# A change to a kernel

A Trainium2 kernel in raw Bass. Each change is traced through the code before it is run; then its result is given, and at the end why.

## The inputs

From the reference program:

~~~python
kernel_name = 'mk_macaron_d1_jaxref_r4_ecbefa'
_drawn_inputs = setup_inputs
def setup_inputs(seed: int=0):
    np.random.seed(seed)
    _w = jnp.asarray
    def _L0_attn_setup():
        import jax, jax.numpy as jnp
        import numpy as np
        EPS = 1.1920929e-07
        def _rms(x):
            return x * jax.lax.rsqrt(jnp.mean(x * x, axis=-1, keepdims=True) + EPS)
        key = jax.random.key(seed)
        k0, k1, k2, k3 = jax.random.split(key, 4)
        B, S, D, DFF = (4, 512, 512, 2048)
        x = jax.random.normal(k0, (B, S, D), dtype=jnp.float32)
        w_qkv = jax.random.normal(k1, (3 * D, D), dtype=jnp.float32) * 0.02
        w_swiglu = jax.random.normal(k2, (2 * DFF, D), dtype=jnp.float32) * 0.02
        w_out = jax.random.normal(k3, (D, DFF), dtype=jnp.float32) * 0.02
        return {'x': x, 'w_qkv': w_qkv, 'w_swiglu': w_swiglu, 'w_out': w_out}
    _L0_attn_in = _L0_attn_setup()
    def _L0_ffn_setup():
        import jax, jax.numpy as jnp
        import numpy as np
        K = 2
        SCALING = 16.0 / 16.0
        key = jax.random.key(seed)
        ks = jax.random.split(key, 7)
        B, T, D, O, E, R = (2, 1024, 512, 512, 8, 16)
        return {'x': jax.random.normal(ks[0], (B, T, D), dtype=jnp.float32), 'W': jax.random.normal(ks[1], (O, D), dtype=jnp.float32) * (1.0 / np.sqrt(D)), 'b': jax.random.normal(ks[2], (O,), dtype=jnp.float32) * 0.02, 'lora_A': jax.random.normal(ks[3], (E, R, D), dtype=jnp.float32) * (1.0 / np.sqrt(D)), 'lora_B': jax.random.normal(ks[4], (E, O, R), dtype=jnp.float32) * 0.02, 'gate_w': jax.random.normal(ks[5], (E, D), dtype=jnp.float32) * 0.02, 'gate_b': jax.random.normal(ks[6], (E,), dtype=jnp.float32) * 0.02}
    _L0_ffn_in = _L0_ffn_setup()
    _d = {'L0_attn_x': _L0_attn_in['x'], 'L0_attn_w_qkv': _L0_attn_in['w_qkv'], 'L0_attn_w_swiglu': _L0_attn_in['w_swiglu'], 'L0_attn_w_out': _L0_attn_in['w_out'], 'L0_ffn_W': _L0_ffn_in['W'], 'L0_ffn_b': _L0_ffn_in['b'], 'L0_ffn_lora_A': _L0_ffn_in['lora_A'], 'L0_ffn_lora_B': _L0_ffn_in['lora_B'], 'L0_ffn_gate_w': _L0_ffn_in['gate_w'], 'L0_ffn_gate_b': _L0_ffn_in['gate_b']}
    _x0 = _d['L0_attn_x']
    _d['L0_attn_x'] = jax.random.normal(jax.random.fold_in(jax.random.key(seed), 1), (4, 1024, 512), dtype=_x0.dtype)
    del _x0
    return _d
def setup_inputs(seed=0):
    import zlib
    import numpy as np
    out = dict(_drawn_inputs(seed))
    spreads = {}
    factors = {'L0_attn_w_qkv': 8.0,
     'L0_attn_w_swiglu': 8.0,
     'L0_attn_w_out': 8.0,
     'L0_ffn_b': 4.645,
     'L0_ffn_gate_b': 23.551}
    for name, (base, spread) in spreads.items():
        noise = np.random.default_rng([zlib.crc32(name.encode()), seed]).standard_normal(out[name].shape)
        drawn = base * np.exp(spread * noise) if base else spread * noise
        out[name] = jnp.asarray(drawn.astype(out[name].dtype))
    for name, factor in factors.items():
        out[name] = (out[name] * factor).astype(out[name].dtype)
    return out
~~~

## The kernel

This version passes the check below. Parts that the changes do not touch are left out, as marked.

~~~python
from contextlib import ExitStack
import numpy as np
import concourse.bass as bass
from concourse import mybir
from concourse.alu_op_type import AluOpType as ALU
F32 = mybir.dt.float32
F32R = mybir.dt.float32r
U32 = mybir.dt.uint32
ACT = mybir.ActivationFunctionType
P = 128
D = 512
KT = D // P
# ... lines 13 to 15 left out
DFF = 2048
NF = DFF // P
TOKENS = 4096
SEQ = 1024
CHUNK = 512
TPC = CHUNK // P
NCH = TOKENS // CHUNK
CPS = SEQ // CHUNK
LN_EPS = 1e-5
RMS_EPS = 1.1920929e-07
SUM_EPS = 1e-6
O_AG = 0
O_B = O_AG + KT * AG
O_W = O_B + D
O_K = O_W + KT * D
O_V = O_K + KT * D
O_Q = O_V + KT * D
RES = O_Q + KT * D
PIECES = 8
PIECE = RES // PIECES
assert PIECE * PIECES == RES and PIECES % 2 == 0
# ... lines 37 to 64 stand in the diff
            return ctx.enter_context(nc.sbuf_tensor(name, shape, dt))
        def bank(name):
            return ctx.enter_context(nc.psum_tensor(name, [P, 512], F32))
        def sem(name):
            return ctx.enter_context(nc.semaphore(name))
        res_hi, res_lo = sb("res_hi", [P, RES], F32R), sb("res_lo", [P, RES], F32R)
        raw = [sb(f"raw{i}", [P, REC]) for i in range(2)]
        rec_hi = [sb(f"rec_hi{i}", [P, REC], F32R) for i in range(2)]
        rec_lo = [sb(f"rec_lo{i}", [P, REC], F32R) for i in range(2)]
        bias_raw = sb("bias_raw", [P, D])
# ... lines 75 to 78 left out
        x0 = [sb(f"x0_{i}", [P, D]) for i in range(2)]
        x1 = sb("x1", [P, D])
        skip = [[sb(f"skip{p}_{t}", [P, D]) for t in range(TPC)] for p in range(2)]
        y_hi = [sb(f"y_hi{p}", [P, KT, CHUNK], F32R) for p in range(2)]
        y_lo = [sb(f"y_lo{p}", [P, KT, CHUNK], F32R) for p in range(2)]
        w_tok, wv_tok, eq_tok = sb("w_tok", [P, D]), sb("wv_tok", [P, D]), sb("eq_tok", [P, D])
        cum_w, cum_wv, yf = sb("cum_w", [P, D]), sb("cum_wv", [P, D]), sb("yf", [P, D])
        carry_w, carry_wv = sb("carry_w", [P, KT]), sb("carry_wv", [P, KT])
# ... lines 87 to 89 left out
        norm = {k: sb(f"norm{k}", [P, D]) for k in (1, 2, 3)}
        xt_hi = {k: sb(f"xt_hi{k}", [P, D], F32R) for k in (1, 2, 3)}
        xt_lo = {k: sb(f"xt_lo{k}", [P, D], F32R) for k in (1, 2, 3)}
        bn6 = {k: sb(f"bn6_{k}", [P, 6]) for k in (1, 2, 3)}
        mv = {k: sb(f"mv{k}", [P, 2]) for k in (1, 2, 3)}
        ve = {k: sb(f"ve{k}", [P, 2]) for k in (1, 2, 3)}
        rs = {k: sb(f"rs{k}", [P, 2]) for k in (1, 2, 3)}
# ... lines 97 to 107 left out
        gt_hi = {k: sb(f"gt_hi{k}", [P, P], F32R) for k in (1, 3)}
        gt_lo = {k: sb(f"gt_lo{k}", [P, P], F32R) for k in (1, 3)}
        qk_sum = {k: sb(f"{k}_sum", [P, 1]) for k in "kq"}
        qk_ms = {k: sb(f"{k}_ms", [P, 1]) for k in "kq"}
        qk_r = {k: sb(f"{k}_r", [P, 1]) for k in "kq"}
        q_neg = sb("q_neg", [P, 1])
# ... lines 114 to 121 stand in the diff
            "rec_hi_ready", "rec_lo_ready",
            "stats1", "stats2", "stats3", "rstd1", "rstd2", "rstd3", "norm1", "norm2", "norm3",
            "t1_done", "t2_done", "t3_done", "xt_hi1", "xt_hi2", "xt_hi3", "xt_lo1", "xt_lo2", "xt_lo3",
            "ag1_done", "ag3_done", "top1", "top3", "ex1", "ex3", "gated1", "gated3",
            "tg1_done", "tg3_done", "gt_hi1", "gt_hi3", "gt_lo1", "gt_lo3", "wb1_done", "wb3_done",
            "resid1", "resid3", "skip_ready", "x1_ready", "x3_ready",
            "k_done", "k_sum", "k_scale", "w_ready", "v_done", "wv_ready", "q_done", "q_sum", "q_scale",
            "eq_ready", "tw_done", "twv_done", "te_done", "cumw_ready", "cumwv_ready", "den_ready",
# ... lines 130 to 132 left out
            "ln1_order", "ln2_order", "ln3_order", "gate1_order", "gate3_order", "sum_order", "y_order",
# ... lines 134 to 136 left out
        raw_loaded = [sem("raw0_loaded"), sem("raw1_loaded")]
        x_loaded = [sem("x0_loaded"), sem("x1_loaded")]
        out_stored = [sem(f"out_stored{t}") for t in range(TPC)]
        def after(eng, name, count):
            if not (isinstance(count, int) and count <= 0):
                eng.wait_ge(S[name], count)
        def apart(eng):
            eng.nop(nofuse=True)
        class Order:
            def __init__(self, eng, name, per, n):
                self.eng, self.sem, self.per, self.n, self.done = eng, S[name], per, n, 0
            def __call__(self, ins):
                ins.then_inc(self.sem, 1)
                self.done += 1
                assert self.done <= self.per
                self.eng.wait_ge(self.sem, self.n * self.per + self.done)
            def end(self):
                assert self.done == self.per, (self.done, self.per)
        def f32(ap):
            return ap.bitcast(F32)
        def sp_load_record(sp, f, ring):
            sp.dma_start(raw[ring][:, :], stream[f % NF]).then_inc(raw_loaded[ring], 16)
        def sp_item(sp, name, f, t, c, last):
            j, m = c + 1, 4 * (c - 1) + t
            if name == "gate" and not (last and f == NF - 1):
                after(sp, "rec_hi_ready", 3 * (NF * c + f + 1))
                after(sp, "rec_lo_ready", 3 * (NF * c + f + 1))
                sp_load_record(sp, f + 2, f % 2)
            elif name == "T1":
                sp_load_x(sp, 4 * j + t, t)
            elif name == "WB3":
                sp_store(sp, m, t, (c - 1) if isinstance(c, int) else None, PAR[0])
        def sp_load_x(sp, n, t):
            after(sp, "x1_ready", n)
            sp.dma_start(x0[(t + 1) % 2][:, :], x[bass.ds((n + 1) * P, P), :]).then_inc(x_loaded[(t + 1) % 2], 16)
        PAR = [0]
        def sp_store(sp, m, t, _, par):
            after(sp, "x3_ready", m + 1)
            sp.dma_start(out[bass.ds(m * P, P), :], skip[par][t][:, :]).then_inc(out_stored[t], 16)
# ... lines 176 to 179 left out
        def pe_transpose4(pe, b, src):
            for kt in range(KT):
                last = pe.transpose(b[:, kt * P:(kt + 1) * P], src[:, kt * P:(kt + 1) * P], ident)
            return last
        def pe_from_x(pe, k, acc, o, width, stop=True):
            for kt in range(KT):
                a, b = o + kt * width, o + (kt + 1) * width
                cols = slice(kt * P, (kt + 1) * P)
                last = mm3(pe, acc, xt_hi[k][:, cols], xt_lo[k][:, cols], res_hi[:, a:b], res_lo[:, a:b],
                           kt == 0, stop and kt == KT - 1)
            return last
        def res_need(end):
            return -(-end // PIECE)
        def pe_item(pe, name, f, t, c, par):
            n, m, F = 4 * (c + 1) + t, 4 * (c - 1) + t, NF * c + f
            ring = f % 2
            if name == "gate":
# ... lines 197 to 200 left out
                for kt in range(KT):
                    cols = slice(kt * P, (kt + 1) * P)
                    last = mm3(pe, bank_g[:, :], rec_hi[ring][:, cols], rec_lo[ring][:, cols],
                               y_hi[par][:, kt, :], y_lo[par][:, kt, :], kt == 0, kt == KT - 1)
                last.then_inc(S["g_done"], 1)
            elif name == "up":
                after(pe, "rec_lo_ready", 3 * F + 2)
                for kt in range(KT):
                    cols = slice(D + kt * P, D + (kt + 1) * P)
                    last = mm3(pe, bank_u[:, :], rec_hi[ring][:, cols], rec_lo[ring][:, cols],
                               y_hi[par][:, kt, :], y_lo[par][:, kt, :], kt == 0, kt == KT - 1)
                last.then_inc(S["u_done"], 1)
            elif name in ("out_a", "out_b"):
                if name == "out_a":
                    after(pe, "rec_lo_ready", 3 * F + 3)
                    after(pe, "hlo_ready", F)
                    if f == 1:
                        after(pe, "x2_ready", 4 * c)
                for t2 in ((0, 1) if name == "out_a" else (2, 3)):
                    cols = slice(t2 * P, (t2 + 1) * P)
                    last = mm3(pe, bank_o[t2][:, :], h_hi[1 - ring][:, cols], h_lo[1 - ring][:, cols],
# ... lines 222 to 234 stand in the diff
                pe_transpose4(pe, b, norm[1]).then_inc(S["t1_done"], 1)
            elif name == "AG1":
                pe.wait_ge(S["res_lo_ready"], res_need(O_B))
                after(pe, "xt_lo1", n + 1)
                pe_from_x(pe, 1, b[:, 0:AG], O_AG, AG).then_inc(S["ag1_done"], 1)
            elif name == "TG1":
                after(pe, "gated1", n + 1)
                pe.transpose(b[:, 0:P], gated[1][:, :], ident).then_inc(S["tg1_done"], 1)
            elif name == "WB1":
                pe.wait_ge(S["res_lo_ready"], res_need(O_K))
                after(pe, "gt_lo1", n + 1)
                pe_from_x(pe, 1, b[:, :], O_W, D, stop=False)
                mm3(pe, b[:, :], gt_hi[1][:, :], gt_lo[1][:, :], res_hi[:, O_B:O_W], res_lo[:, O_B:O_W],
                    False, True).then_inc(S["wb1_done"], 1)
            elif name == "T2":
                after(pe, "norm2", n + 1)
                pe_transpose4(pe, b, norm[2]).then_inc(S["t2_done"], 1)
# ... lines 252 to 257 stand in the diff
                after(pe, "den_ready", n)
                if not (isinstance(m, int) and m < 0):
                    after(pe, "gt_lo3", m + 1)
                pe_from_x(pe, 2, b[:, :], O_V, D).then_inc(S["v_done"], 1)
            elif name == "Q":
                pe.wait_ge(S["res_lo_ready"], PIECES)
                after(pe, "w_ready", n + 1)
                pe_from_x(pe, 2, b[:, :], O_Q, D).then_inc(S["q_done"], 1)
            elif name == "TW":
                after(pe, "wv_ready", n + 1)
                pe_transpose4(pe, b, w_tok).then_inc(S["tw_done"], 1)
            elif name == "TWV":
                after(pe, "eq_ready", n + 1)
                pe_transpose4(pe, b, wv_tok).then_inc(S["twv_done"], 1)
            elif name == "TE":
                after(pe, "cumw_ready", n + 1)
                pe_transpose4(pe, b, eq_tok).then_inc(S["te_done"], 1)
# ... lines 275 to 281 stand in the diff
                after(pe, "x3_ready", m)
                after(pe, "norm3", m + 1)
                pe_transpose4(pe, b, norm[3]).then_inc(S["t3_done"], 1)
            elif name == "AG3":
                after(pe, "xt_lo3", m + 1)
                pe_from_x(pe, 3, b[:, 0:AG], O_AG, AG).then_inc(S["ag3_done"], 1)
            elif name == "TG3":
                after(pe, "gated3", m + 1)
                pe.transpose(b[:, 0:P], gated[3][:, :], ident).then_inc(S["tg3_done"], 1)
            elif name == "WB3":
                if not (isinstance(n, int) and n >= TPC * NCH):
                    after(pe, "den_ready", n + 1)
                after(pe, "gt_lo3", m + 1)
                pe_from_x(pe, 3, b[:, :], O_W, D, stop=False)
                mm3(pe, b[:, :], gt_hi[3][:, :], gt_lo[3][:, :], res_hi[:, O_B:O_W], res_lo[:, O_B:O_W],
                    False, True).then_inc(S["wb3_done"], 1)
        def act_item(act, name, f, t, c, par):
            n, m, F = 4 * (c + 1) + t, 4 * (c - 1) + t, NF * c + f
            ring = f % 2
            if name == "gate":
# ... lines 302 to 317 stand in the diff
            elif part == 1:
                after(eng, "u_done", F - 1)
            else:
                after(eng, "out_done", 2 * (F - 2))
        def raw_count(f, c):
            return 16 * (PIECES // 2 + NF // 2 * c + f // 2 + 1)
        def split_hi(act, part, ring, f, F, c):
            cols = slice(part * PART, (part + 1) * PART)
            if part == 0:
# ... lines 327 to 360 stand in the diff
                after(act, "u_done", NF * c)
                act.activation(y_hi[par][:, :, t * P:(t + 1) * P], yf[:, :].rearrange("p (k m) -> p k m", k=KT),
                               ACT.Copy).then_inc(S["yhi_ready"], 1)
# ... lines 364 to 378 stand in the diff
            elif name in ("out_a", "out_b"):
                if f == 0:
                    after(dve, "out_done", 2 * F - (1 if name == "out_a" else 0))
                    after(dve, "skip_ready", NF // 4 * c)
                    for t2 in ((0, 1) if name == "out_a" else (2, 3)):
                        sk = skip[1 - par][t2]
                        dve.scalar_tensor_tensor(out=sk[:, :], in0=bank_o[t2][:, :], scalar=0.5, in1=sk[:, :],
                                                 op0=ALU.mult, op1=ALU.add).then_inc(S["x2_ready"], 1)
# ... lines 387 to 408 stand in the diff
                apart(dve)
                o(dve.max(top[k][:, :], lg[k][:, :]))
                apart(dve)
                dve.max_index(idx[k][:, :], top[k][:, :], lg[k][:, :]).then_inc(S[f"top{k}"], 1)
                after(dve, f"top{k}", n + 1)
                o(dve.tensor_copy(idxf[k][:, :], idx[k][:, 0:2]))
                after(dve, f"ex{k}", n + 1)
                o(dve.tensor_scalar(gden[k][:, :], ex[k][:, :], 1.0, None, ALU.add))
                o(dve.reciprocal(gts[k][:, 0:1], gden[k][:, :]))
                o(dve.tensor_tensor(gts[k][:, 1:2], gts[k][:, 0:1], ex[k][:, :], ALU.mult))
                dve.tensor_scalar(pick[k][:, 0, :], iota, idxf[k][:, 0:1], gts[k][:, 0:1], ALU.is_equal, ALU.mult)
                o(dve.tensor_scalar(pick[k][:, 1, :], iota, idxf[k][:, 1:2], gts[k][:, 1:2],
                                    ALU.is_equal, ALU.mult))
                o(dve.tensor_tensor(gt[k][:, :], pick[k][:, 0, :], pick[k][:, 1, :], ALU.add))
                o.end()
                after(dve, f"tg{k}_done", n)
                dve.tensor_tensor(gated[k][:, :].rearrange("p (e r) -> p e r", e=E),
                                  b[:, 0:ER].rearrange("p (e r) -> p e r", e=E),
                                  gt[k][:, :].unsqueeze(2).to_broadcast([P, E, R]),
# ... lines 428 to 467 stand in the diff
                    dve.wait_ge(out_stored[t_s], 16 * (chunk - 1))
                dve.tensor_scalar(skip[par_s][t_s][:, :], x1[:, :], skip_ab[:, 0:1], skip_ab[:, 1:2],
# ... lines 470 to 494 stand in the diff
                after(dve, "yhi_ready", n + 1)
                dve.tensor_tensor(y_lo[par][:, :, t * P:(t + 1) * P], yf[:, :].rearrange("p (k m) -> p k m", k=KT),
                                  f32(y_hi[par][:, :, t * P:(t + 1) * P]), ALU.subtract).then_inc(S["ylo_ready"], 1)
        def dve_scan(dve, n, which, cum, carry, b, start, fresh, ready):
            for kt in range(KT):
                cols = slice(kt * P, (kt + 1) * P)
                last = dve.tensor_tensor_scan(cum[:, cols], ones, b[:, cols],
                                              start if fresh else carry[:, kt:kt + 1], ALU.mult, ALU.add)
            last.then_inc(S[ready], 1)
            dve.wait_ge(S[ready], n + 1)
# ... lines 505 to 533 stand in the diff
                sk = skip[1 - par][t]
                pool.tensor_tensor(sk[:, :], sk[:, :], bias_raw[:, :], ALU.add).then_inc(S["resid3"], 1)
        def pool_rstd(pool, k, n):
            o = Order(pool, f"pool{k}_order", 1, n)
            after(pool, f"stats{k}", n + 1)
            apart(pool)
# ... lines 540 to 546 stand in the diff
                x = x0[t % 2]
                pool.tensor_tensor(x[:, :], x[:, :], bias_raw[:, :], ALU.add).then_inc(S["resid1"], 1)
            elif name == "WB1":
                o = Order(pool, "pool2_order", 2, n)
                after(pool, "stats2", n + 1)
                apart(pool)
                pool.tensor_scalar(ve[2][:, 0:1], mv[2][:, 1:2], LN_EPS, 1.0, ALU.add, ALU.mult)
                apart(pool)
                o(pool.tensor_scalar(ve[2][:, 1:2], mv[2][:, 1:2], 1.0 + RMS_EPS, RMS_EPS * LN_EPS,
                                     ALU.mult, ALU.add))
                o(pool.tensor_tensor(rs[2][:, :], ve[2][:, :], minus_half[:, :], ALU.pow))
                apart(pool)
                pool.tensor_scalar(skip_ab[:, 0:1], rs[2][:, 0:1], 1.0, 1.0, ALU.add, ALU.mult)
                pool.tensor_tensor(skip_ab[:, 1:2], rs[2][:, 0:1], mv[2][:, 0:1], ALU.mult).then_inc(S["rstd2"], 1)
                o.end()
            elif name in ("K", "Q"):
                k = name.lower()
                o = Order(pool, f"pool{k}_order", 1 if k == "k" else 2, n)
                after(pool, f"{k}_sum", n + 1)
                apart(pool)
                o(pool.tensor_scalar(qk_ms[k][:, :], qk_sum[k][:, :], 1.0 / D, RMS_EPS, ALU.mult, ALU.add))
                root = pool.tensor_tensor(qk_r[k][:, :], qk_ms[k][:, :], minus_half[:, 0:1], ALU.pow)
                if k == "k":
                    root.then_inc(S["k_scale"], 1)
                else:
                    o(root)
                    apart(pool)
                    pool.tensor_scalar(q_neg[:, :], qk_r[k][:, :], -1.0, 1.0, ALU.mult, ALU.mult)\
# ... lines 575 to 585 stand in the diff
            def chunk(c, par, **which):
                for name, f, t in chunk_items(**which):
                    item(eng, name, f, t, c, par)
            chunk(0, 0, with1=True, with3=False, first=True)
            chunk(1, 1, with1=True, with3=True)
            with fori(0, (NCH - 4) // 2) as pair:
                chunk(pair * 2 + 2, 0, with1=True, with3=True)
                chunk(pair * 2 + 3, 1, with1=True, with3=True)
            chunk(NCH - 2, 0, with1=True, with3=True)
            chunk(NCH - 1, 1, with1=False, with3=True)
# ... lines 596 to 602 stand in the diff
        def _(sp):
            def item(sp, name, f, t, c, par):
                PAR[0] = 1 - par
                sp_item(sp, name, f, t, c, isinstance(c, int) and c == NCH - 1)
            sp.dma_start(x0[0][:, :], x[0:P, :]).then_inc(x_loaded[0], 16)
            sp.dma_start(const[:, :], consts).then_inc(S["const_loaded"], 16)
            sp.dma_start(bias_raw[:, :], half_bias).then_inc(S["const_loaded"], 16)
            sp.dma_start(gbias[:, :], gate_bias).then_inc(S["const_loaded"], 16)
            for i in range(PIECES):
                after(sp, "res_hi_ready", i - 1)
                after(sp, "res_lo_ready", i - 1)
                sp.dma_start(raw[i % 2][:, 0:PIECE], resident[i]).then_inc(raw_loaded[i % 2], 16)
            for i in range(2):
                after(sp, "res_hi_ready", PIECES - 1 + i)
                after(sp, "res_lo_ready", PIECES - 1 + i)
                sp_load_record(sp, i, i)
            whole(sp, item, sp.Fori)
            for t in range(TPC):
                sp.wait_ge(out_stored[t], 16 * NCH)
        @block.gpsimd
        def _(pool):
            pool.memset(minus_half[:, :], -0.5).then_inc(S["const_ready"], 1)
            pool.wait_ge(S["const_ready"], 1)
            pool.wait_ge(S["bias_ready"], 1)
            pool_rstd(pool, 1, 0)
# ... lines 628 to 648 stand in the diff
            pe.wait_ge(S["const_loaded"], 48)
            whole(pe, pe_item, pe.Fori)
def kernel(L0_attn_x, L0_attn_w_qkv, L0_attn_w_swiglu, L0_attn_w_out, L0_ffn_W, L0_ffn_b, L0_ffn_lora_A,
           L0_ffn_lora_B, L0_ffn_gate_w, L0_ffn_gate_b):
    import concourse.bacc as bacc
# ... lines 654 to 659 left out
    xs = arr(L0_attn_x).reshape(TOKENS, D)
    ag = np.concatenate([arr(L0_ffn_lora_A).reshape(ER, D), arr(L0_ffn_gate_w)], 0)
    lora_b = arr(L0_ffn_lora_B).transpose(0, 2, 1).reshape(ER, D)
    wq, wk, wv = (arr(L0_attn_w_qkv)[i * D:(i + 1) * D] for i in range(3))
    resident = np.concatenate([by_k(ag), lora_b, by_k(arr(L0_ffn_W)), by_k(wk), by_k(wv), by_k(wq)], 1)
    resident = np.ascontiguousarray(resident.reshape(P, PIECES, PIECE).transpose(1, 0, 2))
    up, gate = arr(L0_attn_w_swiglu)[:DFF], arr(L0_attn_w_swiglu)[DFF:]
    w_out = arr(L0_attn_w_out).T
    stream = np.stack([
        np.concatenate([by_k(gate[f * P:(f + 1) * P]), by_k(up[f * P:(f + 1) * P]),
                        w_out[(f - 1) % NF * P:((f - 1) % NF + 1) * P]], 1) for f in range(NF)])
    arrays = {
# ... lines 672 to 674 left out
        "bias": np.ascontiguousarray(np.broadcast_to(arr(L0_ffn_b), (P, D))),
# ... lines 676 to 681 left out
    out = nc.dram_tensor("out_rows", (TOKENS, D), F32, kind="ExternalOutput").ap()
# ... lines 683 to 685 left out
~~~

## The check

Each version is built for the chip and then run in the instruction-level simulator with its race detector on. The run must end, and the outputs must be finite and agree with the reference within bounds. A version can fail by a data race, a semaphore race, a deadlock, NaN or inf, wrong values, a read of memory that it has not written, or a refusal by the build. The simulator fills memory that was never written with NaN and refuses most reads of bytes that still belong to an earlier tile.

## Change 1, to the kernel above

~~~diff
--- before.py
+++ after.py
@@ -37,28 +37,32 @@
 REC = 2 * D + D
 PART = 512
 SLOTS = {
-    0: ["T1"], 2: ["AG1"], 3: ["SK", "LN3"], 4: ["TG1"], 5: ["T3"], 6: ["WB1"], 7: ["AG3"], 8: ["T2"],
-    9: ["TG3"], 10: ["K"], 11: ["V"], 12: ["Q"], 13: ["TW", "LN1"], 14: ["TWV", "TE"], 15: ["WB3", "Y"],
+    0: ["T1"], 2: ["AG1"], 3: ["SK", "LN3a"], 4: ["TG1", "LN3b"], 5: ["T3"], 6: ["WB1"], 7: ["LN2b", "AG3"],
+    8: ["T2"], 9: ["TG3"], 10: ["K"], 11: ["V"], 12: ["Q"], 13: ["TW", "LN1a"], 14: ["TWV", "TE"],
+    15: ["LN1b", "Y", "WB3"],
 }
-STAGE1 = ("SK", "LN1", "T1", "AG1", "TG1", "WB1", "T2", "K", "V", "Q", "TW", "TWV", "TE", "Y")
-STAGE3 = ("LN3", "T3", "AG3", "TG3", "WB3")
+STAGE1 = ("SK", "LN1a", "LN1b", "T1", "AG1", "TG1", "WB1", "LN2b", "T2", "K", "V", "Q", "TW", "TWV", "TE",
+          "RA", "RB", "Y")
+STAGE3 = ("LN3a", "LN3b", "T3", "AG3", "TG3", "WB3")
 def chunk_items(with1, with3, first=False):
+    def slot(f, q):
+        for name in SLOTS.get(4 * (f % TPC) + q, ()):
+            if (name in STAGE1 and with1) or (name in STAGE3 and with3) or (name == "SK" and f == 0):
+                yield name
     for f in range(NF):
-        t = f // TPC
         if f == 0:
-            main = [[] if first else ["out_a"], [] if first else ["out_b"], ["gate"], ["up"]]
-        elif f == 1 and first:
-            main = [["gate"], ["out_a"], ["up"], ["out_b"]]
+            order = ([] if first else ["out_a"]) + [*slot(f, 0)] + ([] if first else ["out_b"]) + [*slot(f, 1)]
+            order += ["split0", "gate", *slot(f, 2), "act_gate", "split1", "up", *slot(f, 3),
+                      "act_up", "split2", "low"]
         else:
-            main = [["gate"], ["out_a"], ["up"], ["out_b"]]
-        for q in range(4):
-            for name in main[q]:
-                yield name, f, t
-            if q < 3:
-                yield f"split{q}", f, t
-            for name in SLOTS.get(4 * (f % TPC) + q, ()):
-                if (name in STAGE1 and with1) or (name in STAGE3 and with3) or (name == "SK" and t == 0):
-                    yield name, f, t
+            order = ["gate", "act_gate", *slot(f, 0), "split0", "out_a", *slot(f, 1), "split1", "up", *slot(f, 2)]
+            if f % TPC == TPC - 1 and with1:
+                order += ["act_up", "RA", "low", "RB", "split2"]
+            else:
+                order += ["act_up", "split2", "low"]
+            order += ["out_b", *slot(f, 3)]
+        for name in order:
+            yield name, f, f // TPC
 def build_program(nc, x, resident, stream, half_bias, gate_bias, consts, out):
     with ExitStack() as ctx:
         def sb(name, shape, dt=F32):
@@ -114,8 +118,13 @@
         bank_g, bank_u = bank("bank_g"), bank("bank_u")
         bank_o = [bank(f"bank_o{t}") for t in range(TPC)]
         bank_x = [bank("bank_x0"), bank("bank_x1")]
-        BANK = {"T1": 0, "AG1": 0, "TG1": 0, "WB1": 0, "T2": 0, "K": 0, "V": 1, "Q": 0, "TW": 1,
-                "TWV": 0, "TE": 1, "T3": 1, "AG3": 1, "TG3": 1, "WB3": 1}
+        x0_, x1_ = bank_x
+        BANK = {"T1": x0_, "AG1": x0_, "TG1": x0_, "WB1": x0_, "T2": x0_, "K": x0_, "V": x1_, "Q": x0_,
+                "TW": x1_, "TWV": x0_, "TE": x1_, "T3": x1_, "AG3": x1_, "TG3": x1_, "WB3": x1_}
+        EARLY = dict(BANK, T1=bank_o[0], AG1=bank_o[1], TG1=bank_o[2], WB1=bank_o[3], T2=bank_g, K=bank_u,
+                     TW=bank_g, TWV=bank_u)
+        def side_bank(name, f):
+            return (EARLY if f < 0 else BANK)[name]
         S = {}
         for name in (
             "const_loaded", "bias_ready", "const_ready", "res_hi_ready", "res_lo_ready",
@@ -222,13 +231,13 @@
                                rec_hi[ring][:, 2 * D:REC], rec_lo[ring][:, 2 * D:REC], f == 1, f == 0)
                 last.then_inc(S["out_done"], 1)
             elif name in STAGE1:
-                pe_stage1(pe, name, n, m)
+                pe_stage1(pe, name, n, m, f)
             elif name in STAGE3:
                 pe_stage3(pe, name, n, m)
-        def pe_stage1(pe, name, n, m):
+        def pe_stage1(pe, name, n, m, f):
             if name not in BANK:
                 return
-            b = bank_x[BANK[name]]
+            b = side_bank(name, f)
             if name == "T1":
                 after(pe, "cumwv_ready", n)
                 after(pe, "norm1", n + 1)
@@ -252,6 +261,7 @@
             elif name == "K":
                 pe.wait_ge(S["res_lo_ready"], res_need(O_V))
                 after(pe, "xt_lo2", n + 1)
+                after(pe, "cumwv_ready", n)
                 pe_from_x(pe, 2, b[:, :], O_K, D).then_inc(S["k_done"], 1)
             elif name == "V":
                 pe.wait_ge(S["res_lo_ready"], res_need(O_Q))
@@ -275,7 +285,7 @@
         def pe_stage3(pe, name, n, m):
             if name not in BANK:
                 return
-            b = bank_x[BANK[name]]
+            b = BANK[name]
             den = n if not isinstance(n, int) else min(n, TPC * NCH)
             if name == "T3":
                 after(pe, "den_ready", den)
@@ -302,16 +312,21 @@
                 after(act, "g_done", F + 1)
                 after(act, "hlo_ready", F)
                 act.activation(hid[:, :], bank_g[:, :], ACT.Tanh, scale=0.5).then_inc(S["tanh_ready"], 1)
-            elif name == "up":
+            elif name == "act_up":
                 after(act, "h_ready", F + 1)
                 after(act, "out_done", 2 * (F - 1))
                 act.activation(h_hi[ring][:, :], hid[:, :], ACT.Copy).then_inc(S["hhi_ready"], 1)
             elif name.startswith("split"):
                 split_hi(act, int(name[-1]), 1 - ring, f + 1, F + 1, c)
             elif name in STAGE1:
-                act_stage1(act, name, n, t, c, 1 - par)
+                act_stage1(act, name, n, t, c, 1 - par, f)
             elif name in STAGE3:
-                act_ffn(act, name, 3, m)
+                act_ffn(act, name, 3, m, f)
+            elif name.startswith("res"):
+                i = int(name[3:])
+                cols = slice(i * PIECE, (i + 1) * PIECE)
+                act.wait_ge(raw_loaded[i % 2], 16 * (i // 2 + 1))
+                act.activation(res_hi[:, cols], raw[i % 2][:, 0:PIECE], ACT.Copy).then_inc(S["res_hi_ready"], 1)
         def split_wait_ring(eng, part, F):
             if part == 0:
                 after(eng, "g_done", F - 1)
@@ -327,34 +342,34 @@
                 act.wait_ge(raw_loaded[ring], raw_count(f, c))
             split_wait_ring(act, part, F)
             act.activation(rec_hi[ring][:, cols], raw[ring][:, cols], ACT.Copy).then_inc(S["rec_hi_ready"], 1)
-        def act_ffn(act, name, k, n):
+        def act_ffn(act, name, k, n, f):
             if name == f"T{k}":
                 after(act, f"t{k}_done", n + 1)
                 after(act, f"wb{k}_done", n)
-                act.activation(xt_hi[k][:, :], bank_x[BANK[name]][:, :], ACT.Copy).then_inc(S[f"xt_hi{k}"], 1)
+                act.activation(xt_hi[k][:, :], side_bank(name, f)[:, :], ACT.Copy).then_inc(S[f"xt_hi{k}"], 1)
             elif name == f"AG{k}":
                 after(act, f"top{k}", n + 1)
                 act.activation(ex[k][:, :], top[k][:, 0:1], ACT.Exp, bias=top[k][:, 1:2],
                                scale=-1.0).then_inc(S[f"ex{k}"], 1)
             elif name == f"TG{k}":
                 after(act, f"tg{k}_done", n + 1)
-                act.activation(gt_hi[k][:, :], bank_x[BANK[name]][:, 0:P], ACT.Copy).then_inc(S[f"gt_hi{k}"], 1)
-        def act_stage1(act, name, n, t, c, par):
-            act_ffn(act, name, 1, n)
+                act.activation(gt_hi[k][:, :], side_bank(name, f)[:, 0:P], ACT.Copy).then_inc(S[f"gt_hi{k}"], 1)
+        def act_stage1(act, name, n, t, c, par, f):
+            act_ffn(act, name, 1, n, f)
             if name == "T2":
                 after(act, "t2_done", n + 1)
                 after(act, "q_done", n)
-                act.activation(xt_hi[2][:, :], bank_x[0][:, :], ACT.Copy).then_inc(S["xt_hi2"], 1)
+                act.activation(xt_hi[2][:, :], side_bank(name, f)[:, :], ACT.Copy).then_inc(S["xt_hi2"], 1)
             elif name in ("K", "Q"):
                 k = name.lower()
                 dst, gone, ready, sign = ((w_tok, "tw_done", "w_ready", 1) if k == "k" else
                                           (eq_tok, "te_done", "eq_ready", -1))
                 after(act, f"{k}_done", n + 1)
                 after(act, gone, n)
-                act.activation(dst[:, :], bank_x[BANK[name]][:, :], ACT.Square,
+                act.activation(dst[:, :], side_bank(name, f)[:, :], ACT.Square,
                                accum_out=qk_sum[k][:, :]).then_inc(S[f"{k}_sum"], 1)
                 after(act, f"{k}_scale", n + 1)
-                act.activation(dst[:, :], bank_x[BANK[name]][:, :], ACT.Exp,
+                act.activation(dst[:, :], side_bank(name, f)[:, :], ACT.Exp,
                                scale=(qk_r["k"] if sign > 0 else q_neg)[:, 0:1]).then_inc(S[ready], 1)
             elif name == "Y":
                 after(act, "yf_ready", n + 1)
@@ -364,15 +379,16 @@
         def dve_item(dve, name, f, t, c, par):
             n, m, F = 4 * (c + 1) + t, 4 * (c - 1) + t, NF * c + f
             ring = f % 2
-            if name == "gate":
+            if name == "act_gate":
                 after(dve, "tanh_ready", F + 1)
                 o = Order(dve, "h_order", 1, F)
                 o(dve.scalar_tensor_tensor(out=hid[:, :], in0=hid[:, :], scalar=1.0, in1=bank_g[:, :],
                                            op0=ALU.add, op1=ALU.mult))
                 o.end()
-            elif name == "up":
+            elif name == "act_up":
                 after(dve, "u_done", F + 1)
                 dve.tensor_tensor(hid[:, :], hid[:, :], bank_u[:, :], ALU.mult).then_inc(S["h_ready"], 1)
+            elif name == "low":
                 after(dve, "hhi_ready", F + 1)
                 dve.tensor_tensor(h_lo[ring][:, :], hid[:, :], f32(h_hi[ring][:, :]),
                                   ALU.subtract).then_inc(S["hlo_ready"], 1)
@@ -387,22 +403,28 @@
             elif name.startswith("split"):
                 split_lo(dve, int(name[-1]), 1 - ring, F + 1)
             elif name in STAGE1:
-                dve_stage1(dve, name, n, t, c, 1 - par)
+                dve_stage1(dve, name, n, t, c, 1 - par, f)
             elif name in STAGE3:
-                dve_stage3(dve, name, m, t, 1 - par)
+                dve_stage3(dve, name, m, t, 1 - par, f)
+            elif name.startswith("res"):
+                i = int(name[3:])
+                cols = slice(i * PIECE, (i + 1) * PIECE)
+                after(dve, "res_hi_ready", i + 1)
+                dve.tensor_tensor(res_lo[:, cols], raw[i % 2][:, 0:PIECE], f32(res_hi[:, cols]),
+                                  ALU.subtract).then_inc(S["res_lo_ready"], 1)
         def split_lo(dve, part, ring, F):
             cols = slice(part * PART, (part + 1) * PART)
             after(dve, "rec_hi_ready", 3 * F + part + 1)
             split_wait_ring(dve, part, F)
             dve.tensor_tensor(rec_lo[ring][:, cols], raw[ring][:, cols], f32(rec_hi[ring][:, cols]),
                               ALU.subtract).then_inc(S["rec_lo_ready"], 1)
-        def dve_ffn(dve, name, k, n):
+        def dve_ffn(dve, name, k, n, f):
             if name == f"T{k}":
                 after(dve, f"xt_hi{k}", n + 1)
-                dve.tensor_tensor(xt_lo[k][:, :], bank_x[BANK[name]][:, :], f32(xt_hi[k][:, :]),
+                dve.tensor_tensor(xt_lo[k][:, :], side_bank(name, f)[:, :], f32(xt_hi[k][:, :]),
                                   ALU.subtract).then_inc(S[f"xt_lo{k}"], 1)
             elif name == f"AG{k}":
-                b = bank_x[BANK[name]]
+                b = side_bank(name, f)
                 o = Order(dve, f"gate{k}_order", 8, n)
                 after(dve, f"ag{k}_done", n + 1)
                 o(dve.tensor_tensor(lg[k][:, :], b[:, ER:AG], gbias[:, :], ALU.add))
@@ -428,40 +450,39 @@
                                   ALU.mult).then_inc(S[f"gated{k}"], 1)
             elif name == f"TG{k}":
                 after(dve, f"gt_hi{k}", n + 1)
-                dve.tensor_tensor(gt_lo[k][:, :], bank_x[BANK[name]][:, 0:P], f32(gt_hi[k][:, :]),
+                dve.tensor_tensor(gt_lo[k][:, :], side_bank(name, f)[:, 0:P], f32(gt_hi[k][:, :]),
                                   ALU.subtract).then_inc(S[f"gt_lo{k}"], 1)
-        def dve_ln1(dve, n, t):
-            o = Order(dve, "ln1_order", 1, n)
-            dve.wait_ge(x_loaded[t % 2], XCOUNT(n, t))
-            o(dve.bn_stats(bn6[1][:, :], x0[t % 2][:, :]))
+        def dve_stats(dve, k, n, src):
+            o = Order(dve, f"ln{k}_order", 1, n)
+            o(dve.bn_stats(bn6[k][:, :], src))
             apart(dve)
-            dve.bn_aggr(mv[1][:, :], bn6[1][:, :]).then_inc(S["stats1"], 1)
-            after(dve, "rstd1", n + 1)
-            after(dve, "t1_done", n)
-            dve.tensor_scalar(norm[1][:, :], x0[t % 2][:, :], mv[1][:, 0:1], rs[1][:, 0:1],
-                              ALU.subtract, ALU.mult).then_inc(S["norm1"], 1)
+            dve.bn_aggr(mv[k][:, :], bn6[k][:, :]).then_inc(S[f"stats{k}"], 1)
+        def dve_norm(dve, k, n, src):
+            after(dve, f"rstd{k}", n + 1)
+            after(dve, f"t{k}_done", n)
+            col = 1 if k == 2 else 0
+            dve.tensor_scalar(norm[k][:, :], src, mv[k][:, 0:1], rs[k][:, col:col + 1],
+                              ALU.subtract, ALU.mult).then_inc(S[f"norm{k}"], 1)
         def XCOUNT(n, t):
             return 8 * (n - t % 2) + 16
-        def dve_stage1(dve, name, n, t, c, par):
+        def dve_stage1(dve, name, n, t, c, par, f):
             j = c + 1
-            if name == "LN1":
-                dve_ln1(dve, n + 1, (t + 1) % TPC)
-            dve_ffn(dve, name, 1, n)
+            x_next = x0[(t + 1) % 2][:, :]
+            dve_ffn(dve, name, 1, n, f)
+            if name == "LN1a":
+                dve.wait_ge(x_loaded[(t + 1) % 2], XCOUNT(n + 1, t + 1))
+                dve_stats(dve, 1, n + 1, x_next)
+            elif name == "LN1b":
+                dve_norm(dve, 1, n + 1, x_next)
             if name == "WB1":
-                o = Order(dve, "ln2_order", 1, n)
                 after(dve, "wb1_done", n + 1)
                 after(dve, "resid1", n + 1)
-                dve.scalar_tensor_tensor(out=x1[:, :], in0=bank_x[0][:, :], scalar=0.5, in1=x0[t % 2][:, :],
+                dve.scalar_tensor_tensor(out=x1[:, :], in0=side_bank(name, f)[:, :], scalar=0.5, in1=x0[t % 2][:, :],
                                          op0=ALU.mult, op1=ALU.add).then_inc(S["x1_ready"], 1)
                 after(dve, "x1_ready", n + 1)
-                o(dve.bn_stats(bn6[2][:, :], x1[:, :]))
-                apart(dve)
-                dve.bn_aggr(mv[2][:, :], bn6[2][:, :]).then_inc(S["stats2"], 1)
-                after(dve, "rstd2", n + 1)
-                after(dve, "t2_done", n)
-                dve.tensor_scalar(norm[2][:, :], x1[:, :], mv[2][:, 0:1], rs[2][:, 1:2],
-                                  ALU.subtract, ALU.mult).then_inc(S["norm2"], 1)
-                o.end()
+                dve_stats(dve, 2, n, x1[:, :])
+            elif name == "LN2b":
+                dve_norm(dve, 2, n, x1[:, :])
             elif name == "SK":
                 chunk, par_s, t_s = (j, par, t - 1) if t else (c, 1 - par, TPC - 1)
                 if not (isinstance(chunk, int) and chunk < 2):
@@ -470,25 +491,28 @@
                                   ALU.mult, ALU.subtract).then_inc(S["skip_ready"], 1)
             elif name == "T2":
                 after(dve, "xt_hi2", n + 1)
-                dve.tensor_tensor(xt_lo[2][:, :], bank_x[0][:, :], f32(xt_hi[2][:, :]),
+                dve.tensor_tensor(xt_lo[2][:, :], side_bank(name, f)[:, :], f32(xt_hi[2][:, :]),
                                   ALU.subtract).then_inc(S["xt_lo2"], 1)
             elif name == "V":
                 after(dve, "v_done", n + 1)
                 after(dve, "w_ready", n + 1)
                 after(dve, "twv_done", n)
-                dve.tensor_tensor(wv_tok[:, :], w_tok[:, :], bank_x[1][:, :], ALU.mult).then_inc(S["wv_ready"], 1)
+                dve.tensor_tensor(wv_tok[:, :], w_tok[:, :], side_bank(name, f)[:, :], ALU.mult).then_inc(S["wv_ready"], 1)
             elif name == "TW":
                 after(dve, "tw_done", n + 1)
-                dve_scan(dve, n, 0, cum_w, carry_w, bank_x[1], SUM_EPS, t == 0 and par % CPS == 0, "cumw_ready")
+                dve_scan(dve, n, 0, cum_w, carry_w, side_bank(name, f), SUM_EPS, t == 0 and par % CPS == 0, "cumw_ready")
             elif name == "TE":
                 after(dve, "te_done", n + 1)
+                dve.scalar_tensor_tensor(out=yf[:, :], in0=side_bank(name, f)[:, :], scalar=1.0, in1=cum_w[:, :],
+                                         op0=ALU.add, op1=ALU.mult).then_inc(S["den_ready"], 1)
+            elif name == "RA":
+                after(dve, "den_ready", n + 1)
+                dve.reciprocal(yf[:, 0:D // 2], yf[:, 0:D // 2])
+            elif name == "RB":
                 o = Order(dve, "y_order", 1, n)
-                dve.scalar_tensor_tensor(out=yf[:, :], in0=bank_x[1][:, :], scalar=1.0, in1=cum_w[:, :],
-                                         op0=ALU.add, op1=ALU.mult).then_inc(S["den_ready"], 1)
-                after(dve, "den_ready", n + 1)
-                o(dve.reciprocal(yf[:, :], yf[:, :]))
-                after(dve, "twv_done", n + 1)
-                dve_scan(dve, n, 1, cum_wv, carry_wv, bank_x[0], 0.0, t == 0 and par % CPS == 0, "cumwv_ready")
+                o(dve.reciprocal(yf[:, D // 2:D], yf[:, D // 2:D]))
+                dve_scan(dve, n, 1, cum_wv, carry_wv, side_bank("TWV", f), 0.0, t == 0 and par % CPS == 0,
+                         "cumwv_ready")
                 dve.tensor_tensor(yf[:, :], yf[:, :], cum_wv[:, :], ALU.mult).then_inc(S["yf_ready"], 1)
                 o.end()
             elif name == "Y":
@@ -505,29 +529,24 @@
             dve.tensor_copy(carry[:, :].unsqueeze(2),
                             cum[:, :].rearrange("p (k m) -> p k m", k=KT)[:, :, P - 1:P]).then_inc(S["sum_order"], 1)
             dve.wait_ge(S["sum_order"], 2 * n + which + 1)
-        def dve_stage3(dve, name, m, t, par):
+        def dve_stage3(dve, name, m, t, par, f):
             sk = skip[par][t]
-            if name == "LN3":
-                o = Order(dve, "ln3_order", 1, m)
+            if name == "LN3a":
                 after(dve, "x2_ready", m + 1)
-                o(dve.bn_stats(bn6[3][:, :], sk[:, :]))
-                apart(dve)
-                dve.bn_aggr(mv[3][:, :], bn6[3][:, :]).then_inc(S["stats3"], 1)
-                after(dve, "rstd3", m + 1)
-                after(dve, "t3_done", m)
-                dve.tensor_scalar(norm[3][:, :], sk[:, :], mv[3][:, 0:1], rs[3][:, 0:1],
-                                  ALU.subtract, ALU.mult).then_inc(S["norm3"], 1)
-            dve_ffn(dve, name, 3, m)
+                dve_stats(dve, 3, m, sk[:, :])
+            elif name == "LN3b":
+                dve_norm(dve, 3, m, sk[:, :])
+            dve_ffn(dve, name, 3, m, f)
             if name == "WB3":
                 after(dve, "wb3_done", m + 1)
                 after(dve, "resid3", m + 1)
-                dve.scalar_tensor_tensor(out=sk[:, :], in0=bank_x[1][:, :], scalar=0.5, in1=sk[:, :],
+                dve.scalar_tensor_tensor(out=sk[:, :], in0=BANK[name][:, :], scalar=0.5, in1=sk[:, :],
                                          op0=ALU.mult, op1=ALU.add).then_inc(S["x3_ready"], 1)
         def pool_item(pool, name, f, t, c, par):
             n, m = 4 * (c + 1) + t, 4 * (c - 1) + t
             if name in STAGE1:
                 pool_stage1(pool, name, n, t)
-            elif name == "LN3":
+            elif name == "LN3a":
                 pool_rstd(pool, 3, m)
             elif name == "T3":
                 after(pool, "norm3", m + 1)
@@ -540,7 +559,7 @@
             o(pool.tensor_scalar(ve[k][:, 0:1], mv[k][:, 1:2], LN_EPS, 1.0, ALU.add, ALU.mult))
             pool.tensor_tensor(rs[k][:, 0:1], ve[k][:, 0:1], minus_half[:, 0:1], ALU.pow).then_inc(S[f"rstd{k}"], 1)
         def pool_stage1(pool, name, n, t):
-            if name == "LN1":
+            if name == "LN1a":
                 pool_rstd(pool, 1, n + 1)
             elif name == "T1":
                 after(pool, "norm1", n + 1)
@@ -575,11 +594,15 @@
                         .then_inc(S["q_scale"], 1)
                 o.end()
         def whole(eng, item, fori):
+            for name in ("res0", "T1", "res1", "AG1", "LN1a", "res2", "TG1", "LN1b", "res3", "WB1", "res4",
+                         "LN2b", "res5", "res6", "res7"):
+                item(eng, name, -1, 0, -1, 1)
             for t in range(TPC):
-                if t:
-                    item(eng, "SK", -1, t, -1, 1)
-                for name in ("T1", "AG1", "TG1", "WB1", "T2", "K", "V", "Q", "TW", "TWV", "TE", "Y", "LN1"):
-                    item(eng, name, -1, t, -1, 1)
+                for name, ahead in (("T2", 0), ("SK", 1), ("T1", 1), ("K", 0), ("AG1", 1), ("LN1a", 1), ("V", 0),
+                                    ("Q", 0), ("TG1", 1), ("LN1b", 1), ("TW", 0), ("WB1", 1), ("TWV", 0),
+                                    ("TE", 0), ("LN2b", 1), ("RA", 0), ("RB", 0), ("Y", 0)):
+                    if t + ahead < TPC:
+                        item(eng, name, -1, t + ahead, -1, 1)
             if item is act_item or item is dve_item:
                 for part in range(3):
                     item(eng, f"split{part}", -1, TPC - 1, 0, 1)
@@ -596,7 +619,7 @@
             for name in ("out_a", "out_b"):
                 item(eng, name, 0, 0, NCH, 0)
             for t in range(TPC):
-                for name in ("LN3", "T3", "AG3", "TG3", "WB3"):
+                for name in ("LN3a", "LN3b", "T3", "AG3", "TG3", "WB3"):
                     item(eng, name, 0, t, NCH, 0)
         block = ctx.enter_context(nc.Block())
         @block.sync
@@ -628,21 +651,14 @@
             whole(pool, pool_item, pool.Fori)
         @block.scalar
         def _(act):
-            for i in range(PIECES):
-                cols = slice(i * PIECE, (i + 1) * PIECE)
-                act.wait_ge(raw_loaded[i % 2], 16 * (i // 2 + 1))
-                act.activation(res_hi[:, cols], raw[i % 2][:, 0:PIECE], ACT.Copy).then_inc(S["res_hi_ready"], 1)
             whole(act, act_item, act.Fori)
         @block.vector
         def _(dve):
             dve.wait_ge(S["const_loaded"], 48)
             dve.tensor_scalar(bias_raw[:, :], bias_raw[:, :], 0.5, None, ALU.mult).then_inc(S["bias_ready"], 1)
-            dve_ln1(dve, 0, 0)
-            for i in range(PIECES):
-                cols = slice(i * PIECE, (i + 1) * PIECE)
-                after(dve, "res_hi_ready", i + 1)
-                dve.tensor_tensor(res_lo[:, cols], raw[i % 2][:, 0:PIECE], f32(res_hi[:, cols]),
-                                  ALU.subtract).then_inc(S["res_lo_ready"], 1)
+            dve.wait_ge(x_loaded[0], 16)
+            dve_stats(dve, 1, 0, x0[0][:, :])
+            dve_norm(dve, 1, 0, x0[0][:, :])
             whole(dve, dve_item, dve.Fori)
         @block.tensor
         def _(pe):
~~~

### Trace

1. The hunks in order, without judgement.
 - SLOTS, STAGE1, STAGE3 and `chunk_items`: LN1 and LN3 are split into a and b items, and the LN2 tail becomes LN2b. RA, RB, `act_gate`, `act_up` and `low` are new items, and the per-f order changes.
 - BANK now holds tensors. EARLY gives the prologue (f < 0) bank_o[0..3], bank_g and bank_u. `side_bank` picks between the two.
 - PE: f is passed on, and K gains `after(pe, "cumwv_ready", n)`. The T1 branch keeps its two waits as context.
 - ACT: `up` becomes `act_up`, and `res` items write res_hi from raw.
 - DVE: the gate and up items are split, `res` items write res_lo, `dve_ln1` becomes `dve_stats` and `dve_norm`, and the reciprocal is cut into RA and RB.
 - Pool: its rstd items follow LN1a and LN3a.
 - `whole`: a new opening sequence mixes res0..res7 with tile 0 and with LN1 of tile 1. The prologue loop then runs tile t+1 ahead of tile t.
 - The `scalar` and `vector` blocks lose their res loops. DVE now does LN of tile 0 through `dve_stats` and `dve_norm`.

2. Sizes for the resident waits. AG's definition is left out. O_AG = 0 and O_B = 4·AG. The gate logits occupy `ER:AG`. The inputs have E = 8 and R = 16, so ER is 128 and AG is 136, by `ag` concatenating ER and E rows. That gives O_B = 544, O_W = 1056, O_K = 3104, RES = 9248 and PIECE = 1156. `res_need(O_B)` is 1 and `res_need(O_K)` is 3.

3. Opening, DVE side: does the start finish? DVE waits const_loaded 48 and scales the bias, then waits `x_loaded[0]` at 16. SP loads x0[0] first, so this is met. `dve_stats(dve, 1, 0, ...)` waits on ln1_order at 0·1+1 = 1, incremented by its own bn_stats. `dve_norm` waits rstd1 at 1. Pool gives that from `pool_rstd(pool, 1, 0)`, which waits stats1 at 1. norm1 becomes 1, so the start completes.

4. First items. res0: ACT waits raw_loaded[0] at 16 and gives res_hi_ready 1, then DVE gives res_lo_ready 1. T1 of tile 0: PE has `after(pe, "cumwv_ready", 0)`, which drops out as an int that is not positive. norm1 is 1, so bank_o[0] is written. ACT reads it after t1_done 1 and DVE after xt_hi1 1. res1: raw_loaded[1] at 16, res_lo_ready 2. AG1: PE needs res_lo_ready 1 and xt_lo1 1 and writes bank_o[1], and DVE's gate chain waits ag1_done 1. ACT's Exp waits top1 at 1, which DVE increments from `max_index` before waiting ex1. No wait is left unmet here, and each bank is handed on by a semaphore.

5. Next item on DVE: LN1a with t = 0, c = -1, so n = 0. The code is `dve.wait_ge(x_loaded[(t + 1) % 2], XCOUNT(n + 1, t + 1))`, that is x_loaded[1] against 8·(1 − 1) + 16 = 16. Who loads x0[1]? The only such DMA is in `sp_load_x`, reached from the T1 item: `sp.dma_start(x0[(t + 1) % 2][:, :], x[bass.ds((n + 1) * P, P), :])`. SP reaches that inside `whole(sp, item, sp.Fori)`. Before `whole`, SP runs the unchanged resident loop and two record loads.

6. How far does SP get by then? It issues piece i after `after(sp, "res_lo_ready", i - 1)`. Pieces 0 and 1 need nothing, piece 2 needs 1, piece 3 needs 2, and piece 4 needs 3. res_lo_ready is 2 once res0 and res1 are done on DVE. res2 stands after LN1a in the opening tuple `("res0", "T1", "res1", "AG1", "LN1a", "res2", ...)`. So SP stops at piece 4, waiting for res_lo_ready 3, and never reaches `whole`.

7. Can another engine supply the third increment? `res_lo_ready` is incremented only by DVE's `res` branch, and the old standalone loop is removed. ACT may run on through res2 (raw_loaded[0] at 32 from piece 2), but that raises only res_hi_ready. DVE holds at x_loaded[1], SP holds at res_lo_ready, and each waits for the other. In the old order `dve_ln1(dve, 0, 0)` was followed by all eight pieces, and LN1 of tile 1 came later, after SP had entered `whole`. The cycle is closed on every schedule.

8. A second place is the prologue loop order T2(t), SK(t+1), T1(t+1), K(t). For t = 0 the T1 item carries n = 1. PE's T1 branch keeps `after(pe, "cumwv_ready", n)`, hence a wait for 1. cumwv_ready rises only in `dve_scan(dve, n, 1, ...)` inside RB. RB(0) comes after TE(0), which needs te_done from PE, and PE issues K, V, Q, TW, TWV and TE of tile 0 after T1(1). PE would wait for a product of its own later instructions. K's added wait at n = 0 drops out and does not help. This is an independent cycle, met later than the first.

9. Does the steady-state T1 wait survive? For f = 0 of a real chunk, T1 of n comes after the former tile's RB, so cumwv_ready n is reachable there. Only the overlapped prologue breaks it.

10. Could a race be reported before the stop? Before the stop the opening writes bank_o[0], bank_o[1] and bank_o[2], with no other user yet. The Trainium skill's PSUM page asks for ordering by bank and quadrant when two engines touch one. T1's PE write, ACT read and DVE read go through t1_done and xt_hi1 in turn. raw[0] is refilled by piece 2 only after res_hi_ready 1 and res_lo_ready 1. Pool's bias add to x0[0] needs norm1 at 1, after DVE's last read of the unbiased rows. bn_aggr follows bn_stats behind the ln1_order wait. Nothing unordered shows before the block.

11. Operands: RA and RB are fp32 SBUF halves of yf, 256 columns each. RA waits den_ready n+1, and RB's y_order wait precedes the final multiply, with the scan instructions between. `dve_stats` leaves out `o.end()`, but its single call matches per = 1. No build refusal is seen here.

12. Weighing. Two waits cannot be met. The first is DVE at x_loaded[1] >= 16 against SP at res_lo_ready >= 3, in the opening sequence. The second is PE at cumwv_ready >= 1 in T1 of tile 1. Both hold on every schedule, and no race, NaN or refusal was found ahead of them. The forecast is that the run stops with engines waiting for ever, before the second tile's statistics are taken.

Verdict before the run: it deadlocks (chance of passing: 2 in 100).

### Result

The version deadlocked.

~~~text
DeadlockException: Deadlock detected!
simulate(): machine quiescent with 11 timeline(s) still parked — deadlock:
  Core 0: SP waits for DVE, DVE waits for SP.
  The program has branches, so an instruction said to be still to come may never run.
  Core 0: SP is stuck at I-66 (DMACopy, kernel.py:637): res_lo_ready (Sem104) is 2 and must be >= 3. DVE I-4068 (TensorTensor, kernel.py:413) would add 1, but comes 3 instructions after I-4063, where DVE is stuck; 5 more instructions would add to it.
  Core 0: DVE is stuck at I-4063 (BNStats, kernel.py:457): x1_loaded (Sem189) is 0 and must be >= 16. SP I-82 (DMACopy, kernel.py:180) would add 16, but comes 11 instructions after I-66, where SP is stuck; 11 more instructions would add to it.
  Core 0: ACT is stuck at I-1799 (Activation, kernel.py:329): raw0_loaded (Sem186) is 32 and must be >= 48. SP I-66 (DMACopy, kernel.py:637) would add 16, but SP is stuck at it; 50 more instructions would add to it.
  Core 0: PL is stuck at I-764 (EventSemaphore, just befo
~~~

## Trying a fix

Steps 5 to 7 hold: DVE I-4063 wants x1_loaded 16 from SP I-82, while SP I-66 wants res_lo_ready 3. Loading x0[1] ahead of the pieces cuts that cycle. Step 8's T1 wait needs curing too; prologue T1 writes bank_o[0], not TWV's bank. The PL line is cut.

~~~diff
--- before.py
+++ after.py
@@ -172,5 +172,5 @@
                 after(sp, "rec_lo_ready", 3 * (NF * c + f + 1))
                 sp_load_record(sp, f + 2, f % 2)
-            elif name == "T1":
+            elif name == "T1" and (f, t) != (-1, 0):
                 sp_load_x(sp, 4 * j + t, t)
             elif name == "WB3":
@@ -240,5 +240,6 @@
             b = side_bank(name, f)
             if name == "T1":
-                after(pe, "cumwv_ready", n)
+                if f >= 0:
+                    after(pe, "cumwv_ready", n)
                 after(pe, "norm1", n + 1)
                 pe_transpose4(pe, b, norm[1]).then_inc(S["t1_done"], 1)
@@ -632,4 +633,5 @@
             sp.dma_start(bias_raw[:, :], half_bias).then_inc(S["const_loaded"], 16)
             sp.dma_start(gbias[:, :], gate_bias).then_inc(S["const_loaded"], 16)
+            sp_load_x(sp, 0, 0)
             for i in range(PIECES):
                 after(sp, "res_hi_ready", i - 1)
~~~

x0[1] is loaded once, with no wait before it, so XCOUNT's counts stay. T1 of tile 1 no longer waits for RB; bank_o[0] is free through xt_lo1, and K's cumwv_ready wait guards bank_u. The remaining risk is a bank handover or wait in the left-out lines, chiefly the gate branch, and RB's dropped twv_done wait, which te_done should cover. A pass is likely. Chance of passing: 82 in 100.

The patched version passed the check.

The run confirms that the patched version ends, with no race and with values in bounds; it was not run on a chip. The patch cures both cycles and gives up no overlap. No hunk was tested alone, so the need for the `if f >= 0:` hunk rests on the code. In the forecast, "x0[1] is loaded once" is true of tile 1 only: `sp_load_x` refills `x0[1]` for tile 3 and later odd tiles.

## Why change 1 failed

The deciding rule is in the code: each engine meets its waits in stream order, so an increment that stands behind a wait cannot help to meet it. Before the change, DVE split all eight pieces before it waited for tile 1, and T1 of a tile followed the whole of the former tile, whose scan raised `cumwv_ready`.

The second fault falls under the same rule, applied to PE and DVE. In the prologue the T1 wait protects nothing, because EARLY gives T1 and TWV different banks; from f = 0 on both use `bank_x[0]`, and the patch keeps it there, though from tile 5 on T1's `norm1` wait already orders the two: DVE raises `norm1` in LN1b, after the former tile's RB.

A chip would hang too, as the Trainium skill's page on debugging hangs describes for unsatisfiable semaphore waits (not run).

The trace in hindsight. Steps 5 to 7 decided the result, and their arithmetic holds. Step 7 left ACT's progress open beyond res2; the message puts it at res4, the first item that needs 48 on `raw0_loaded`. Step 2's AG = 136 was inferred past a left-out line, but the verdict does not need it. Step 8's second cycle follows from the code, though the failing run stopped earlier; the patched version lacks it through `if f >= 0:`. Step 10 found no race before the stop, and the run reported none.

To carry over. When startup work is interleaved across engines, list for each moved wait the instruction that meets it and every wait before that instruction in its own stream. Here the producing DMA stood behind a loop that needed the consumer's later items.
